# A change to a kernel

A Trainium2 kernel in Tile. Each change is traced through the code before it is run; then its result is given, and at the end why.

## The inputs

The reference program's inputs, by name, type and shape:

~~~text
x: float32 [8, 64, 64, 256]
L0_conv_w_qkv: float32 [256, 512]
L0_conv_b_qkv: float32 [512]
L0_conv_dw_kernel: float32 [3, 3, 256, 1]
L0_conv_dw_bias: float32 [256]
L0_conv_w_out: float32 [256, 256]
L0_conv_b_out: float32 [256]
L1_conv_wf: float32 [256, 32]
L1_conv_bf: float32 [32]
L1_conv_uf: float32 [1, 32]
L1_conv_wg: float32 [256, 32]
L1_conv_bg: float32 [32]
L1_conv_ug: float32 [1, 32]
L1_conv_wh: float32 [256, 32]
L1_conv_bh: float32 [32]
L1_conv_uh: float32 [1, 32]
L1_conv_wv: float32 [32, 256]
L1_conv_bv: float32 [256]
L1_conv_uv: float32 [1, 256]
L1_conv_gamma: float32 [1]
~~~

## The kernel

This version passes the check below.

~~~python
from collections import defaultdict, deque
from contextlib import ExitStack
from functools import cache, partial
from types import SimpleNamespace
import concourse.bass as bass
import concourse.tile as tile
from concourse import mybir
from concourse._compat import with_exitstack
from concourse.masks import make_identity
F32 = mybir.dt.float32
I32 = mybir.dt.int32
AF = mybir.ActivationFunctionType
ALU = mybir.AluOpType
AX = mybir.AxisListType
P = 128
C = 256
H = W = 64
N = H * W
TB = 512
NB = N // TB
D = 32
NQ = P // D
L2_EPS = 1e-12
SUM_MAX, SUM_MIN = 1e20, 1e-20
def quad(r):
    return slice(r * D, (r + 1) * D)
class Task:
    def __init__(self, pieces, cost=0.0, due=0, needs=(), ready=0):
        self.pieces, self.cost, self.due = deque(pieces), cost, due
        self.needs, self.ready = list(needs), ready
        self.done, self.blockers = None, ()
    def can_start(self, t):
        return t >= self.ready and all(
            n.done is not None and n.done + lag <= t for n, lag in self.needs
        )
class Flow:
    def __init__(self, base, fill):
        self.base, self.fill = base, fill
        self.t = 0
        self.first, self.fixed = defaultdict(list), defaultdict(list)
        self.waiting = ([], [])
        self.open = None
        self.behind = 0.0
        self.held = None
    def at(self, t, piece, lane=0, cost=0.0):
        self.fixed[t].append((piece, lane, cost))
    def before_values(self, t, piece):
        self.first[t].append(piece)
    def add(self, lane, task):
        self.waiting[lane].append(task)
        return task
    def piece(self, task):
        task.pieces.popleft()()
        if not task.pieces:
            task.done = self.t
            for lane in self.waiting:
                if task in lane:
                    lane.remove(task)
            if self.open is task:
                self.open = None
    def require(self, *tasks):
        for task in tasks:
            if task.done is not None:
                continue
            if task.blockers:
                self.require(*task.blockers)
            elif task in self.waiting[0] + self.waiting[1]:
                self.require(*(n for n, _ in task.needs))
                while task.done is None:
                    self.piece(task)
            else:
                assert False, "a fixed piece is needed before its step"
    def choose(self, lane):
        if lane == 0 and self.open is not None:
            return self.open
        tasks = [k for k in self.waiting[lane] if k.can_start(self.t)]
        return min(tasks, key=lambda k: k.due) if tasks else None
    def rate(self, lane):
        total, most = 0.0, 0.0
        for k in sorted(self.waiting[lane], key=lambda k: k.due):
            total += k.cost * len(k.pieces)
            most = max(most, total / max(1, k.due - self.t))
        return most
    def step(self, scores, values):
        spent = list(self.base) if scores else [0.0, 0.0]
        spent[1] += self.behind
        if scores:
            scores()
        for piece in self.first.pop(self.t, ()):
            piece()
        if self.held:
            self.held()
        self.held = values
        for piece, lane, cost in self.fixed.pop(self.t, ()):
            piece()
            spent[lane] += cost
        for lane in range(2):
            goal = max(self.fill[lane], spent[lane] + self.rate(lane))
            while True:
                task = self.choose(lane)
                if task is None or spent[lane] + task.cost / 2 > goal:
                    break
                if lane == 0:
                    self.open = task
                spent[lane] += task.cost
                self.piece(task)
        self.behind = max(0.0, spent[1] - self.fill[1])
        self.t += 1
    def drain(self):
        while self.waiting[0] or self.waiting[1] or self.fixed or self.first or self.held:
            self.step(None, None)
def product(nc, out, lhsT, rhs, start=True, stop=True):
    for r in range(lhsT.shape[1] // D):
        nc.tensor.matmul(out[quad(r), :], lhsT=lhsT[:, quad(r)], rhs=rhs, start=start, stop=stop)
@with_exitstack
def tile_attention_blocks(
    ctx: ExitStack,
    tc: tile.TileContext,
    xT: bass.AP,
    w_qkv: bass.AP,
    b_qkv: bass.AP,
    dw: bass.AP,
    dw_bias: bass.AP,
    w_out: bass.AP,
    b_out: bass.AP,
    wfgh: bass.AP,
    bfgh: bass.AP,
    ufgh: bass.AP,
    wv: bass.AP,
    bv: bass.AP,
    uv: bass.AP,
    gamma: bass.AP,
    out: bass.AP,
):
    nc = tc.nc
    B = xT.shape[0]
    PSUM = bass.MemoryType.PSUM
    const = ctx.enter_context(tc.tile_pool(name="const", bufs=1))
    ps_mm = ctx.enter_context(tc.tile_pool(name="ps_mm", bufs=2, space=PSUM))
    def mm_tile(name):
        return ps_mm.tile([P, TB], F32, tag="mm", name=name)
    ident = const.tile([P, P], F32, name="ident")
    make_identity(nc, ident)
    ones = const.tile([P, P], F32, name="ones")
    nc.gpsimd.memset(ones, 1.0)
    wqkv_sb = const.tile([P, 2, 2 * C], F32, name="wqkv_sb")
    nc.sync.dma_start(out=wqkv_sb, in_=w_qkv.rearrange("(k p) m -> p k m", p=P))
    bqkv_sb = const.tile([P, 4], F32, name="bqkv_sb")
    nc.sync.dma_start(out=bqkv_sb, in_=b_qkv)
    dw_sb = const.tile([P, 2, 9], F32, name="dw_sb")
    nc.scalar.dma_start(out=dw_sb, in_=dw)
    nc.vector.tensor_scalar_mul(dw_sb, dw_sb, 1.0 / 6.0)
    dwb_sb = const.tile([P, 2], F32, name="dwb_sb")
    nc.scalar.dma_start(out=dwb_sb, in_=dw_bias)
    wout_sb = const.tile([P, 2, C], F32, name="wout_sb")
    nc.scalar.dma_start(out=wout_sb, in_=w_out.rearrange("(k p) m -> p k m", p=P))
    nc.vector.tensor_scalar_mul(wout_sb, wout_sb, 1.0 / 6.0)
    wcomb = const.tile([P, 2, 3 * D], F32, name="wcomb")
    bcomb = const.tile([3 * D, 1], F32, name="bcomb")
    wv_sb = const.tile([P, C], F32, name="wv_sb")
    bias_o = const.tile([P, 2], F32, name="bias_o")
    def second_layer_weights():
        prep_ctx = ExitStack()
        prep = prep_ctx.enter_context(tc.tile_pool(name="prep", bufs=2))
        def rows(ap, n, name):
            t = prep.tile([P, n], F32, name=name, bufs=1)
            nc.scalar.dma_start(out=t, in_=ap.to_broadcast([P, n]))
            return t
        u_r = [rows(ufgh[z], D, f"u_r{z}") for z in range(3)]
        uv_r = rows(uv, C, "uv_r")
        gam = rows(gamma, 1, "gam")
        raw = prep.tile([P, 2, 3, D], F32, name="raw", bufs=1)
        for z in range(3):
            nc.scalar.dma_start(
                out=raw[:, :, z, :], in_=wfgh[z].rearrange("(k p) m -> p k m", p=P)
            )
        bout_c = prep.tile([P, 2], F32, name="bout_c", bufs=1)
        nc.scalar.dma_start(out=bout_c, in_=b_out)
        bv_c = prep.tile([P, 2], F32, name="bv_c", bufs=1)
        nc.scalar.dma_start(out=bv_c, in_=bv)
        b_raw = prep.tile([3 * D, 1], F32, name="b_raw", bufs=1)
        nc.scalar.dma_start(out=b_raw, in_=bfgh)
        wv_raw = prep.tile([P, C], F32, name="wv_raw", bufs=1)
        for r in range(NQ):
            nc.scalar.dma_start(out=wv_raw[quad(r), :], in_=wv)
        def rsqrt_of(total, name):
            t = prep.tile([P, 1], F32, tag="sn_t", name=f"{name}_t")
            nc.vector.tensor_scalar_max(t, total, L2_EPS)
            nc.scalar.activation(t, t, AF.Sqrt)
            r = prep.tile([P, 1], F32, tag="sn_r", name=f"{name}_r")
            nc.vector.reciprocal(r, t)
            return r
        def inv_sigma(name, w3, u_r, kp):
            kc, n = len(w3), w3[0].shape[1]
            prod = prep.tile([P, C], F32, tag="sn_p", name=f"{name}_p")
            pv = prod[:kp, : kc * n].rearrange("p (k n) -> p k n", k=kc)
            for k in range(kc):
                nc.vector.tensor_mul(pv[:, k, :], w3[k], u_r[:kp, :])
            a = prep.tile([P, 2], F32, tag="sn_a", name=f"{name}_a")
            nc.vector.tensor_reduce(a[:kp, :kc], pv, AX.X, ALU.add)
            a2 = prep.tile([P, 2], F32, tag="sn_a2", name=f"{name}_a2")
            nc.vector.tensor_mul(a2[:kp, :kc], a[:kp, :kc], a[:kp, :kc])
            pa = mm_tile(f"{name}_pa")
            nc.tensor.matmul(
                pa[:, :kc], lhsT=ones[:kp, :], rhs=a2[:kp, :kc], start=True, stop=True
            )
            ss = prep.tile([P, 1], F32, tag="sn_s", name=f"{name}_s")
            nc.vector.tensor_reduce(ss, pa[:, :kc], AX.X, ALU.add)
            ra = rsqrt_of(ss, f"{name}_a")
            va = prep.tile([P, 2], F32, tag="sn_v", name=f"{name}_v")
            nc.vector.tensor_scalar_mul(va[:kp, :kc], a[:kp, :kc], ra[:kp])
            vb = prep.tile([P, 2, P], F32, tag="sn_vb", name=f"{name}_vb")
            for k in range(kc):
                nc.vector.tensor_scalar_mul(vb[:kp, k, :], ones[:kp, :], va[:kp, k : k + 1])
            pb = mm_tile(f"{name}_pb")
            for k in range(kc):
                nc.tensor.matmul(
                    pb[:, :n], lhsT=vb[:kp, k, :], rhs=w3[k], start=(k == 0), stop=(k == kc - 1)
                )
            bs = prep.tile([P, C], F32, tag="sn_b", name=f"{name}_b")
            nc.vector.tensor_copy(bs[:, :n], pb[:, :n])
            nc.vector.tensor_mul(prod[:, :n], bs[:, :n], bs[:, :n])
            nc.vector.tensor_reduce(ss, prod[:, :n], AX.X, ALU.add)
            rb = rsqrt_of(ss, f"{name}_b")
            nc.vector.tensor_scalar_mul(prod[:, :n], bs[:, :n], rb)
            nc.vector.tensor_mul(prod[:, :n], prod[:, :n], bs[:, :n])
            sg = prep.tile([P, 1], F32, tag="sn_g", name=f"{name}_g")
            nc.vector.tensor_reduce(sg, prod[:, :n], AX.X, ALU.add)
            inv = prep.tile([P, 1], F32, tag="sn_i", name=f"{name}_i")
            nc.vector.reciprocal(inv, sg)
            return inv
        for z in range(3):
            inv = inv_sigma("fgh"[z], [raw[:, k, z, :] for k in range(2)], u_r[z], P)
            nc.vector.tensor_scalar_mul(raw[:, :, z, :], raw[:, :, z, :], inv)
        fgh = raw.rearrange("p k z d -> p k (z d)")
        woutT = prep.tile([P, 2, C], F32, name="woutT", bufs=1)
        for k in range(2):
            pt = mm_tile(f"wt_{k}")
            for m in range(2):
                nc.tensor.transpose(
                    pt[:, m * P : (m + 1) * P], wout_sb[:, m, k * P : (k + 1) * P], ident
                )
            nc.vector.tensor_copy(woutT[:, k, :], pt[:, :C])
        for m in range(2):
            pw = mm_tile(f"wc_{m}")
            for k in range(2):
                nc.tensor.matmul(
                    pw[:, : 3 * D],
                    lhsT=woutT[:, k, m * P : (m + 1) * P],
                    rhs=fgh[:, k, :],
                    start=(k == 0),
                    stop=(k == 1),
                )
            nc.vector.tensor_copy(wcomb[:, m, :], pw[:, : 3 * D])
        pb = mm_tile("bc")
        for k in range(2):
            nc.tensor.matmul(
                pb[: 3 * D, 0:1],
                lhsT=fgh[:, k, :],
                rhs=bout_c[:, k : k + 1],
                start=(k == 0),
                stop=(k == 1),
            )
        nc.vector.tensor_add(bcomb, pb[: 3 * D, 0:1], b_raw)
        inv = inv_sigma("v", [wv_raw[:D, :]], uv_r, D)
        nc.vector.tensor_scalar(wv_sb, wv_raw, inv, gam, ALU.mult, ALU.mult)
        nc.vector.scalar_tensor_tensor(bias_o, bv_c, gam, bout_c, ALU.mult, ALU.add)
        prep_ctx.close()
    second_layer_weights()
    seen = [const.tile([P, 3 * NB, TB // D], F32, name=f"seen{i}") for i in range(2)]
    for t in seen:
        nc.gpsimd.memset(t, 1.0)
    def attention(images, load_x, out_rows, exact):
        pools = ExitStack()
        sfx = "e" if exact else ""
        state = pools.enter_context(tc.tile_pool(name=f"state{sfx}", bufs=1))
        xpool = pools.enter_context(tc.tile_pool(name=f"xpool{sfx}", bufs=2))
        work = pools.enter_context(tc.tile_pool(name=f"work{sfx}", bufs=2))
        dram = pools.enter_context(
            tc.tile_pool(name=f"dram{sfx}", bufs=2, space=bass.MemoryType.DRAM)
        )
        ptp = pools.enter_context(tc.tile_pool(name=f"ptp{sfx}", bufs=2 if exact else 3))
        ps_sc = pools.enter_context(tc.tile_pool(name=f"ps_sc{sfx}", bufs=1, space=PSUM))
        ps_av = pools.enter_context(tc.tile_pool(name=f"ps_av{sfx}", bufs=1, space=PSUM))
        qv = state.tile([P, NB, TB], F32, name="qv")
        kv = state.tile([P, NB, TB], F32, name="kv")
        act = [state.tile([P, 2, TB], F32, name=f"act{i}") for i in range(NB)]
        f4 = state.tile([P, NB, P], F32, name="f4")
        gq = state.tile([P, 2, TB], F32, name="gq")
        h_sb = state.tile([P, N // P, D], F32, name="h_sb")
        def sc_tile(name):
            return ps_sc.tile([P, NQ, TB], F32, tag="sc", name=name)
        def weights_of(sc, name, scale):
            pt = ptp.tile([P, NQ, TB], F32, tag="pt", name=name)
            nc.scalar.activation(pt, sc, AF.Exp, scale=scale)
            return pt
        def reciprocals(pz, rt, name):
            zt = work.tile([P, TB], F32, tag="zt", name=f"zt_{name}", bufs=1)
            nc.vector.transpose(zt, pz)
            z = zt.rearrange("p (b j) -> p b j", j=D)[:, :, 0]
            nc.vector.reciprocal(rt, z)
            rr = work.tile([P, TB], F32, tag="rr", name=f"rr_{name}", bufs=1)
            nc.vector.transpose(
                rr.rearrange("p (b j) -> p b j", j=D),
                rt.unsqueeze(2).to_broadcast([P, TB // D, D]),
            )
            return rr
        def negated_rows(negm, name):
            pm = mm_tile(f"pm_{name}")
            for r in range(NQ):
                for c in range(4):
                    nc.tensor.matmul(
                        pm[r * D : r * D + 1, c * P : (c + 1) * P],
                        lhsT=negm[:, c, r : r + 1],
                        rhs=ident,
                        start=True,
                        stop=True,
                    )
            nm = work.tile([P, TB], F32, tag="nm", name=f"nm_{name}", bufs=2)
            for r in range(NQ):
                row = slice(r * D, r * D + 1)
                nc.vector.tensor_copy(nm[row, :], pm[row, :])
            return nm
        def image(b):
            hv, qh, kh, kn, xt, vs, part = {}, {}, {}, {}, {}, {}, {}
            @cache
            def recs():
                return work.tile([P, 3 * NB, TB // D], F32, tag="recs", name=f"recs_{b}")
            def note():
                for t, op in zip(seen, (ALU.max, ALU.min)):
                    nc.vector.tensor_tensor(t, t, recs(), op)
            def load(i):
                xt[i] = xpool.tile([P, 2, TB], F32, tag="x", name=f"x_{b}_{i}")
                nc.sync.dma_start(out=xt[i], in_=load_x(b, i))
            def project(i, m, k):
                if k == 0:
                    part[i, m] = mm_tile(f"pq_{b}_{i}_{m}")
                pq = part[i, m]
                product(
                    nc, pq, wqkv_sb[:, k, m * P : (m + 1) * P], xt[i][:, k, :], k == 0, k == 1
                )
                if k == 0:
                    return
                bias = bqkv_sb[:, m : m + 1]
                if m == 0:
                    qh[i] = work.tile([P, TB], F32, tag="qh", name=f"qh_{b}_{i}")
                    nc.scalar.activation(qh[i], pq, AF.Identity, bias=bias)
                elif m == 1:
                    for wq in range(2):
                        nc.scalar.activation(
                            qv.rearrange("p n (j i q) -> p n j i q", j=4, q=2)[
                                :, :, :, i * 8 : (i + 1) * 8, wq
                            ],
                            pq.rearrange("p (i n q j) -> p n j i q", i=8, n=NB, q=2)[
                                :, :, :, :, wq
                            ],
                            AF.Identity,
                            bias=bias,
                        )
                elif m == 2:
                    kh[i] = work.tile([P, TB], F32, tag="kh", name=f"kh_{b}_{i}")
                    nc.scalar.activation(kh[i], pq, AF.Identity, bias=bias)
                else:
                    kn[i] = work.tile([P, TB], F32, tag="kn", name=f"kn_{b}_{i}", bufs=1)
                    nc.scalar.activation(kn[i], pq, AF.Identity, bias=bias)
                    nc.scalar.activation(
                        kv.rearrange("p n (r i w) -> p n r i w", r=NB, w=8)[:, :, i],
                        pq.rearrange("p (i n w) -> p n i w", i=8, n=NB),
                        AF.Identity,
                        bias=bias,
                    )
            def swish(i, half):
                k = (kn if half else kh)[i]
                t = work.tile([P, TB], F32, tag="relu", name=f"kt_{b}_{i}_{half}")
                nc.vector.tensor_scalar(t, k, 3.0, -3.0, ALU.min, ALU.max)
                v = state.tile(
                    [P, 10, W + 2], F32, tag=f"hv{half}", name=f"hv_{b}_{i}_{half}",
                    bufs=NB if half else 3,
                )
                hv[i, half] = v
                nc.gpsimd.memset(v[:, :, 0:1], 0.0)
                nc.gpsimd.memset(v[:, :, W + 1 : W + 2], 0.0)
                if i == 0:
                    nc.gpsimd.memset(v[:, 0, :], 0.0)
                if i == NB - 1:
                    nc.gpsimd.memset(v[:, 9, :], 0.0)
                nc.vector.scalar_tensor_tensor(
                    v[:, 1:9, 1 : W + 1],
                    t.rearrange("p (r w) -> p r w", w=W), 3.0,
                    k.rearrange("p (r w) -> p r w", w=W), ALU.add, ALU.mult,
                )
                if i:
                    before = hv[i - 1, half]
                    nc.gpsimd.tensor_copy(before[:, 9, 1 : W + 1], v[:, 1, 1 : W + 1])
                    nc.gpsimd.tensor_copy(v[:, 0, 1 : W + 1], before[:, 8, 1 : W + 1])
            def conv(i, half, taps):
                o = act[i][:, half, :].rearrange("p (r w) -> p r w", w=W)
                for tap in taps:
                    src = hv[i, half][:, tap // 3 : tap // 3 + 8, tap % 3 : tap % 3 + W]
                    wt = dw_sb[:, half, tap : tap + 1]
                    if tap == 0:
                        nc.scalar.activation(
                            o, src, AF.Identity, bias=dwb_sb[:, half : half + 1], scale=wt
                        )
                    else:
                        nc.vector.scalar_tensor_tensor(o, src, wt, o, ALU.mult, ALU.add)
            def sources(kind, i):
                return (qv[:, i, :], kv[:, i, :]) if kind else (qh[i], kh[i])
            def values(kind, i):
                k = sources(kind, i)[1]
                pt = mm_tile(f"pv_{b}_{kind}_{i}")
                for c in range(4):
                    cols = slice(c * P, (c + 1) * P)
                    product(nc, pt[:, cols], k[:, cols], ident)
                vs[kind, i] = work.tile([P, 4, P], F32, tag="vs", name=f"vs_{b}_{kind}_{i}")
                nc.scalar.copy(vs[kind, i], pt.rearrange("p (c d) -> p c d", c=4))
            def window_unit(kind, i):
                nm = f"{b}_{'hv'[kind]}{i}"
                u = {}
                def maxima():
                    q, k = sources(kind, i)
                    negm = work.tile([P, 4, NQ], F32, tag="negm", name=f"negm_{nm}")
                    for c in range(4):
                        sc = sc_tile(f"sm_{nm}_{c}")
                        for r in range(NQ):
                            nc.tensor.matmul(
                                sc[:, r, :], lhsT=q[quad(r), c * P : (c + 1) * P],
                                rhs=k[quad(r), :], start=True, stop=True,
                            )
                        nc.vector.tensor_reduce(negm[:, c, :], sc, AX.X, ALU.max, negate=True)
                    u["nm"] = negated_rows(negm, nm)
                def scores(c):
                    q, k = sources(kind, i)
                    if exact and c == 0:
                        maxima()
                    sc = sc_tile(f"s_{nm}_{c}")
                    for r in range(NQ):
                        nc.tensor.matmul(
                            sc[:, r, :], lhsT=k[quad(r), c * P : (c + 1) * P],
                            rhs=q[quad(r), :], start=True, stop=not exact,
                        )
                        if exact:
                            row = slice(r * D, r * D + 1)
                            nc.tensor.matmul(
                                sc[:, r, :], lhsT=ones[row, :], rhs=u["nm"][row, :],
                                start=False, stop=True,
                            )
                    u[c] = weights_of(sc, f"p_{nm}_{c}", D**-0.5)
                def weighted(c):
                    if c == 0:
                        u["num"] = ps_av.tile([P, TB], F32, tag="num", name=f"num_{nm}")
                    for r in range(NQ):
                        nc.tensor.matmul(
                            u["num"][quad(r), :], lhsT=vs[kind, i][:, c, quad(r)],
                            rhs=u[c][:, r, :], start=(c == 0), stop=(c == 3),
                        )
                def add():
                    u["acc"] = work.tile([P, NQ, TB], F32, tag="acc", name=f"acc_{nm}", bufs=1)
                    nc.vector.tensor_add(u["acc"], u.pop(0), u.pop(1))
                def sums(z):
                    if z == "acc":
                        u["sum"] = ps_av.tile([P, TB], F32, tag="sum", name=f"sum_{nm}")
                    pt = u.pop(z)
                    for r in range(NQ):
                        nc.tensor.matmul(
                            u["sum"][quad(r), :], lhsT=ones[:, :D], rhs=pt[:, r, :],
                            start=(z == "acc"), stop=(z == 3),
                        )
                def release():
                    u["num_sb"] = work.tile(
                        [P, TB], F32, tag="nums" if kind else "ctxh", name=f"nums_{nm}"
                    )
                    nc.scalar.copy(u["num_sb"], u["num"])
                def norm():
                    num = u["num_sb"]
                    rr = reciprocals(u["sum"], recs()[:, kind * NB + i, :], nm)
                    nc.vector.tensor_mul(num, num, rr)
                    u["ctx"] = num
                    if kind:
                        u["ctx"] = work.tile([P, NQ, P], F32, tag="shuf", name=f"shuf_{nm}")
                        via = dram.tile([P, NQ, P], F32, tag="via", name=f"via_{nm}")
                        nc.sync.dma_start(out=via, in_=num.rearrange("p (j c) -> p j c", j=4))
                        for j in range(4):
                            nc.sync.dma_start(
                                out=u["ctx"][quad(j), :, :],
                                in_=via.rearrange("(r d) j c -> d j r c", d=D)[:, j],
                            )
                def context():
                    a = act[i][:, kind, :]
                    t = work.tile([P, TB], F32, tag="tmp", name=f"tmp_{nm}", bufs=1)
                    if kind:
                        def view(ap):
                            return ap.rearrange("p (s h m) -> p h s m", s=8, h=4)
                        nc.vector.tensor_tensor(
                            view(t),
                            u["ctx"].rearrange("p h (s m) -> p h s m", s=8),
                            view(a),
                            ALU.add,
                        )
                    else:
                        nc.vector.tensor_add(t, u["ctx"], a)
                    r = work.tile([P, TB], F32, tag="relu", name=f"ct_{nm}")
                    nc.vector.tensor_scalar(r, t, 3.0, 0.0, ALU.add, ALU.max)
                    nc.vector.scalar_tensor_tensor(a, r, 6.0, t, ALU.min, ALU.mult)
                return SimpleNamespace(
                    steps=4, scores=scores, weighted=weighted, add=add, sums=sums,
                    release=release, norm=norm, context=context,
                )
            def next_layer(i):
                st = {}
                def project_fgh(k):
                    if k == 0:
                        st["pf"] = mm_tile(f"pf_{b}_{i}")
                    pf = st["pf"]
                    product(nc, pf, wcomb[:, k, :], act[i][:, k, :], k == 0, k == 1)
                    if k == 0:
                        return
                    t = work.tile([P, TB], F32, tag="fgh", name=f"fgh_{b}_{i}", bufs=1)
                    st["t"] = t
                    nc.scalar.activation(t[: 3 * D, :], pf[: 3 * D, :], AF.Identity, bias=bcomb)
                    for r in range(NQ):
                        nc.sync.dma_start(
                            out=f4[quad(r), i, :], in_=t[quad(0), r * P : (r + 1) * P]
                        )
                    nc.sync.dma_start(out=gq[quad(i % NQ), i // NQ, :], in_=t[quad(1), :])
                def turn_h():
                    ph = mm_tile(f"ph_{b}_{i}")
                    for c in range(4):
                        nc.tensor.transpose(
                            ph[:, c * D : (c + 1) * D],
                            st["t"][quad(2), c * P : (c + 1) * P],
                            ident[quad(2), quad(2)],
                        )
                    nc.vector.tensor_copy(
                        h_sb[:, i * 4 : (i + 1) * 4, :],
                        ph[:, : 4 * D].rearrange("p (c d) -> p c d", d=D),
                    )
                return project_fgh, turn_h
            def global_unit(j):
                nm = f"{b}_l{j}"
                u = {}
                def queries():
                    u["g"] = work.tile([P, TB], F32, tag="g4", name=f"g4_{nm}")
                    for r in range(NQ):
                        nc.sync.dma_start(
                            out=u["g"][quad(r), :], in_=gq[quad(j % NQ), j // NQ, :]
                        )
                def maxima():
                    m = work.tile([P, 4, 2, NQ], F32, tag="max", name=f"max_{nm}")
                    for c in range(4):
                        for z in range(2):
                            sc = sc_tile(f"sm_{nm}_{c}_{z}")
                            for r in range(NQ):
                                nc.tensor.matmul(
                                    sc[:, r, :],
                                    lhsT=u["g"][quad(r), c * P : (c + 1) * P],
                                    rhs=f4[quad(r), z * 4 : (z + 1) * 4, :],
                                    start=True, stop=True,
                                )
                            nc.vector.tensor_reduce(m[:, c, z, :], sc, AX.X, ALU.max)
                    one = work.tile([P, 4], F32, tag="max1", name=f"max1_{nm}")
                    nc.vector.tensor_reduce(
                        one, m.rearrange("p c z r -> p c (z r)"), AX.X, ALU.max, negate=True
                    )
                    negm = work.tile([P, 4, NQ], F32, tag="negm", name=f"negm_{nm}")
                    nc.vector.tensor_copy(negm, one.unsqueeze(2).to_broadcast([P, 4, NQ]))
                    u["nm"] = negated_rows(negm, nm)
                def scores(c):
                    if exact and c == 0:
                        maxima()
                    sc = sc_tile(f"s_{nm}_{c}")
                    for r in range(NQ):
                        nc.tensor.matmul(
                            sc[:, r, :], lhsT=f4[quad(r), c, :], rhs=u["g"][quad(r), :],
                            start=True, stop=not exact,
                        )
                        if exact:
                            row = slice(r * D, r * D + 1)
                            nc.tensor.matmul(
                                sc[:, r, :], lhsT=ones[row, :], rhs=u["nm"][row, :],
                                start=False, stop=True,
                            )
                    u[c] = weights_of(sc, f"p_{nm}_{c}", 1.0)
                def weighted(c):
                    if c == 0:
                        u["num"] = ps_av.tile([P, TB], F32, tag="num", name=f"num_{nm}")
                    for r in range(NQ):
                        nc.tensor.matmul(
                            u["num"][quad(r), :], lhsT=h_sb[:, c * 4 + r, :], rhs=u[c][:, r, :],
                            start=(c == 0), stop=(c == NB - 1),
                        )
                def add(c):
                    if c == 1:
                        u["acc"] = work.tile([P, NQ, TB], F32, tag="acc", name=f"acc_{nm}", bufs=1)
                        nc.vector.tensor_add(u["acc"], u.pop(0), u.pop(1))
                    else:
                        nc.vector.tensor_add(u["acc"], u["acc"], u.pop(c))
                def release():
                    u["num_sb"] = work.tile([P, TB], F32, tag="nums", name=f"nums_{nm}")
                    nc.scalar.copy(u["num_sb"], u["num"])
                def fold():
                    acc = u["acc"]
                    nc.vector.tensor_add(acc[:, 0:2, :], acc[:, 0:2, :], acc[:, 2:4, :])
                    nc.vector.tensor_add(acc[:, 0, :], acc[:, 0, :], acc[:, 1, :])
                def sums():
                    u["sum"] = ps_av.tile([P, TB], F32, tag="sum", name=f"sum_{nm}")
                    product(nc, u["sum"], ones, u["acc"][:, 0, :])
                def norm():
                    rr = reciprocals(u["sum"], recs()[:, 2 * NB + j, :], nm)
                    nc.vector.tensor_mul(u["num_sb"], u["num_sb"], rr)
                    if j == NB - 1 and not exact:
                        note()
                def result(m, k):
                    if k == 0:
                        u["po"] = mm_tile(f"po_{nm}_{m}")
                    po = u["po"]
                    cols = slice(m * P, (m + 1) * P)
                    product(
                        nc,
                        po,
                        wv_sb[:, cols] if k == 2 else wout_sb[:, k, cols],
                        u["num_sb"] if k == 2 else act[j][:, k, :],
                        k == 0,
                        k == 2,
                    )
                    if k == 2:
                        ot = work.tile([P, TB], F32, tag="ot", name=f"ot_{nm}_{m}")
                        nc.scalar.activation(ot, po, AF.Identity, bias=bias_o[:, m : m + 1])
                        nc.sync.dma_start(out=out_rows(b, m)[:, j * TB : (j + 1) * TB], in_=ot)
                return SimpleNamespace(
                    steps=NB, queries=queries, scores=scores, weighted=weighted, add=add,
                    release=release, fold=fold, sums=sums, norm=norm, result=result,
                )
            return SimpleNamespace(
                load=load, project=project, swish=swish, conv=conv, values=values,
                next_layer=next_layer, h=[window_unit(0, i) for i in range(NB)],
                v=[window_unit(1, i) for i in range(NB)], l=[global_unit(j) for j in range(NB)],
            )
        PROD, ADD, FOLD, NORM, SWISH, TAPS, CONTEXT = 0.86, 2.3, 1.95, 2.5, 1.15, 1.5, 1.9
        flow = Flow(base=(1.95, 0.0), fill=(3.35, 3.2))
        ims = [image(b) for b in images]
        units, t = [], 0
        def place(u):
            nonlocal t
            u.t = t
            units.append(u)
            t += u.steps
        place(ims[0].h[0])
        for n, im in enumerate(ims):
            for u in im.h[1:] + im.v:
                place(u)
            if n + 1 < len(ims):
                place(ims[n + 1].h[0])
            elif exact:
                place(SimpleNamespace(steps=12, scores=lambda c: None, weighted=lambda c: None))
            for u in im.l:
                place(u)
        before = {id(u): units[k - 1] for k, u in enumerate(units)}
        def fixed_piece(t, piece, lane=0, cost=0.0):
            task = Task([piece])
            def run():
                piece()
                task.done = flow.t
            flow.at(t, run, lane, cost)
            return task
        for u in units:
            e = u.t + u.steps
            if hasattr(u, "fold"):
                for c in range(1, NB):
                    flow.at(u.t + c + 1, partial(u.add, c), 1, ADD)
                u.released = fixed_piece(e, partial(lambda u: (u.must(), u.release()), u))
                flow.at(e, u.fold, 1, FOLD)
                flow.at(e + 2, u.sums, 0, PROD)
                u.normed = fixed_piece(e + 3, u.norm, 1, NORM)
            elif hasattr(u, "add"):
                flow.at(u.t + 2, u.add, 1, ADD)
                for c, z in ((3, "acc"), (4, 2), (5, 3)):
                    flow.at(u.t + c, partial(u.sums, z), 0, PROD)
                u.released = fixed_piece(e, partial(lambda u: (u.must(), u.release()), u))
                u.normed = fixed_piece(
                    e + 2, partial(lambda u: (u.must_norm(), u.norm()), u), 1, NORM
                )
            u.must = u.must_norm = u.must_scores = u.must_values = lambda: None
            u.must_step = lambda c: None
        done = Task([])
        done.done = -100
        loads = []
        def load(im, i, *tasks):
            k = len(loads)
            loads.append(tasks)
            loaded = Task([])
            for task in tasks:
                task.needs.append((loaded, 2))
            def start():
                im.load(i)
                loaded.done = flow.t
            if k < 2:
                start()
                loaded.done = -2
                return
            loaded.blockers = loads[k - 2]
            left = list(loads[k - 2])
            def after(task, last):
                def run():
                    last()
                    left.remove(task)
                    if not left:
                        start()
                return run
            for task in left:
                task.pieces[-1] = after(task, task.pieces[-1])
        def project_task(im, i, m, due, ready, needs=()):
            pieces = [partial(im.project, i, m, k) for k in range(2)]
            return flow.add(0, Task(pieces, PROD, due, needs, ready))
        for n, im in enumerate(ims):
            last = ims[n - 1] if n else None
            h, v, l = im.h, im.v, im.l
            near, far, sw, cv = {}, {}, {}, {}
            v0 = v[0].t
            def near_tasks(i):
                u = h[i]
                ready = max(0, before[id(u)].t if u.t else 0)
                needs = [(sw[i - 2, 0], 1), (im.pv[0, i - 2], 1)] if i > 1 else []
                for m in (0, 2):
                    near[i, m] = project_task(im, i, m, u.t - 1, ready, needs)
            def far_tasks(i):
                for m in (1, 3):
                    needs = [(sw[i - 1, 1], 1)] if m == 3 and i else []
                    if last:
                        ready, due = last.l[i].t, last.l[i].t + 8
                    else:
                        ready, due = 0, h[i].t
                    far[i, m] = project_task(im, i, m, due, ready, needs)
            def swish_task(i, half):
                if half:
                    needs = [(far[i, 3], 1)]
                    due = (last.l[i].t + 10) if last else h[i].t + 6
                else:
                    needs = [(near[i, 2], 1)]
                    if i > 2:
                        needs.append((cv[i - 3, 0], 0))
                    due = h[i].t + 2
                sw[i, half] = flow.add(1, Task([partial(im.swish, i, half)], SWISH, due, needs))
            def conv_task(i, half):
                needs = [(sw[min(i + 1, NB - 1), half], 2)]
                if last:
                    needs += [(k, 0) for k in last.results[i]]
                due = (h[i].t + 7) if half == 0 else v[i].t + 7
                taps = ((0, 1, 2), (3, 4), (5, 6), (7, 8))
                pieces = [partial(im.conv, i, half, k) for k in taps]
                cv[i, half] = flow.add(1, Task(pieces, TAPS, due, needs))
            im.pv = {}
            def values_task(kind, i):
                u = (v if kind else h)[i]
                ready = before[id(u)].t + 1 if u.t else 0
                needs = [(near[i, 2], 1)] if kind == 0 else [(far[k, 3], 2) for k in range(NB)]
                im.pv[kind, i] = flow.add(
                    0, Task([partial(im.values, kind, i)], PROD, u.t, needs, ready)
                )
            im.near, im.far, im.sw, im.cv = near, far, sw, cv
            for i in range(NB):
                near_tasks(i)
                values_task(0, i)
                far_tasks(i)
                for half in range(2):
                    swish_task(i, half)
                if i:
                    for half in range(2):
                        conv_task(i - 1, half)
            for half in range(2):
                conv_task(NB - 1, half)
            for i in range(NB):
                values_task(1, i)
            context = {}
            for kind, us in enumerate((h, v)):
                for i, u in enumerate(us):
                    lag = 3 if kind else 1
                    context[kind, i] = flow.add(
                        1,
                        Task(
                            [u.context], CONTEXT, u.t + (11 if kind else 9),
                            [(cv[i, kind], 0), (u.normed, lag)],
                        ),
                    )
            pf, turned = {}, {}
            for i in range(NB):
                project_fgh, turn_h = im.next_layer(i)
                turned[i] = Task([turn_h])
                def last_half(i=i, project_fgh=project_fgh, turned=turned):
                    if i:
                        flow_first(turned[i - 1])
                    project_fgh(1)
                    flow.before_values(flow.t + 1, partial(flow_first, turned[i]))
                def flow_first(task):
                    if task.done is None:
                        flow.piece(task)
                due = min(v[i].t + 14, l[0].t + i - 2)
                needs = [(context[0, i], 1), (context[1, i], 1)]
                pf[i] = flow.add(0, Task([partial(project_fgh, 0), last_half], PROD, due, needs))
            im.results = {}
            for j, u in enumerate(l):
                im.results[j] = [
                    flow.add(
                        0,
                        Task(
                            [partial(u.result, m, k) for k in range(3)], PROD,
                            u.t + u.steps + (7 if j < NB - 1 else 8), [(u.normed, 1)],
                        ),
                    )
                    for m in range(2)
                ]
                queries = Task([])
                u.asked = queries
                def ask(u=u, j=j, pf=pf):
                    if u.asked.done is None:
                        flow.require(pf[j])
                        u.queries()
                        u.asked.done = flow.t
                u.ask = ask
                at = l[j - 1].t + 2 if j else u.t - 3
                flow.at(max(at, 0), ask)
            for i in range(NB):
                def h_scores(i=i, near=near):
                    flow.require(near[i, 0], near[i, 2])
                h[i].must_scores = h_scores
                v[i].must_scores = lambda far=far: flow.require(*far.values())
                v[i].must_values = lambda i=i, pv=im.pv: flow.require(pv[1, i])
                h[i].must_values = lambda i=i, pv=im.pv: flow.require(pv[0, i])
                if i > 1:
                    h[i].must = lambda i=i, context=context: flow.require(context[0, i - 2])
                    v[i].must_norm = lambda i=i, context=context: flow.require(context[1, i - 2])
                    l[i].must = lambda i=i, im=im: flow.require(*im.results[i - 2])
                def l_step(c, pf=pf, turned=turned, u=l[i]):
                    u.ask()
                    flow.require(pf[c])
                    if turned[c].done is None:
                        flow.piece(turned[c])
                l[i].must_step = l_step
        def order_loads():
            for n, im in enumerate(ims):
                if n == 0:
                    for i in range(NB):
                        load(im, i, im.near[i, 0], im.near[i, 2], im.far[i, 1], im.far[i, 3])
                else:
                    for i in range(1, NB):
                        load(im, i, im.near[i, 0], im.near[i, 2])
                if n + 1 < len(ims):
                    nxt = ims[n + 1]
                    load(nxt, 0, nxt.near[0, 0], nxt.near[0, 2])
                    for i in range(NB):
                        load(nxt, i, nxt.far[i, 1], nxt.far[i, 3])
        def unit_scores(u, c):
            if c == 0:
                u.must_scores()
            u.must_step(c)
            u.scores(c)
        def unit_values(u, c):
            if c == 0:
                u.must_values()
            u.weighted(c)
        with tc.manual_schedule():
            order_loads()
            for u in units:
                for c in range(u.steps):
                    assert flow.t == u.t + c
                    flow.step(partial(unit_scores, u, c), partial(unit_values, u, c))
            flow.drain()
        pools.close()
    xv = xT.rearrange("b (k p) n -> b p k n", p=P)
    ov = out.rearrange("(b m p) n -> b m p n", m=2, p=P)
    attention(
        range(B),
        lambda b, i: xv[b, :, :, i * TB : (i + 1) * TB],
        lambda b, m: ov[b, m],
        exact=False,
    )
    check = ctx.enter_context(tc.tile_pool(name="check", bufs=1))
    lim = check.tile([P, 2], F32, name="lim")
    nc.vector.tensor_reduce(lim[:, 0:1], seen[0], AX.XY, ALU.max)
    nc.vector.tensor_reduce(lim[:, 1:2], seen[1], AX.XY, ALU.min)
    nc.vector.tensor_single_scalar(lim[:, 0:1], lim[:, 0:1], SUM_MAX, ALU.is_le)
    nc.vector.tensor_single_scalar(lim[:, 1:2], lim[:, 1:2], SUM_MIN, ALU.is_ge)
    good = mm_tile("good")
    nc.tensor.matmul(good[0:1, 0:2], lhsT=ones[:, 0:1], rhs=lim, start=True, stop=True)
    total = check.tile([1, 1], F32, name="total")
    nc.vector.tensor_reduce(total, good[0:1, 0:2], AX.X, ALU.add)
    flag = check.tile([1, 1], I32, name="flag")
    nc.vector.tensor_copy(flag, total)
    fine = nc.values_load(flag[0:1, 0:1], min_val=0, max_val=2 * P)
    with tc.If(fine < 2 * P):
        with tc.For_i(0, B) as b:
            attention(
                [b],
                lambda b, i: xT[bass.ds(b, 1)].rearrange("o (k p) n -> p (o k) n", p=P)[
                    :, :, i * TB : (i + 1) * TB
                ],
                lambda b, m: out[bass.ds(b * C + m * P, P), :],
                exact=True,
            )
def kernel(**inputs):
    import numpy as np
    import concourse.bacc as bacc
    from concourse.bass_utils import run_bass_kernel_spmd
    a = {k.split("_", 2)[-1] if k != "x" else k: np.asarray(v) for k, v in inputs.items()}
    B = a["x"].shape[0]
    def columns(v, n):
        return v.reshape(n, P).T
    laid = {
        "xT": a["x"].reshape(B, N, C).transpose(0, 2, 1),
        "w_qkv": a["w_qkv"],
        "b_qkv": columns(a["b_qkv"], 4),
        "dw": a["dw_kernel"].reshape(9, 2, P).transpose(2, 1, 0),
        "dw_bias": columns(a["dw_bias"], 2),
        "w_out": a["w_out"],
        "b_out": columns(a["b_out"], 2),
        "wfgh": np.stack([a["wf"], a["wg"], a["wh"]]),
        "bfgh": np.concatenate([a["bf"], a["bg"], a["bh"]]).reshape(3 * D, 1),
        "ufgh": np.stack([a["uf"], a["ug"], a["uh"]]),
        "wv": a["wv"],
        "bv": columns(a["bv"], 2),
        "uv": a["uv"],
        "gamma": a["gamma"].reshape(1, 1),
    }
    nc = bacc.Bacc("TRN2", target_bir_lowering=False, num_devices=1)
    arrays, args = {}, []
    for name, v in laid.items():
        v = np.ascontiguousarray(v)
        arrays[f"in_{name}"] = v
        args.append(
            nc.dram_tensor(f"in_{name}", v.shape, mybir.dt.from_np(v.dtype), kind="ExternalInput").ap()
        )
    args.append(nc.dram_tensor("out_0", (B * C, N), F32, kind="ExternalOutput").ap())
    with tile.TileContext(nc) as tc:
        tile_attention_blocks(tc, *args)
    r = run_bass_kernel_spmd(nc, [arrays], core_ids=[0])
    out = np.asarray(r.results[0]["out_0"]).reshape(B, C, N)
    return np.ascontiguousarray(out.transpose(0, 2, 1)).reshape(B, H, W, C)
~~~

## The check

Each version is built for the chip and then run in the instruction-level simulator with its race detector on. The run must end, and the outputs must be finite and agree with the reference within bounds. A version can fail by a data race, a semaphore race, a deadlock, NaN or inf, wrong values, a read of memory that it has not written, or a refusal by the build. The simulator fills memory that was never written with NaN and refuses most reads of bytes that still belong to an earlier tile. Tile gives a tile its slot at its first write; tiles of one tag take their slots in the order in which the code first writes them, while other ready work may be reordered; a deadlock over slots is found when the kernel is built.

## Change 1, to the kernel above

~~~diff
--- before.py
+++ after.py
@@ -24,6 +24,7 @@
 SUM_MAX, SUM_MIN = 1e20, 1e-20
 def quad(r):
     return slice(r * D, (r + 1) * D)
+PROD, ADD, FOLD, NORM, SWISH, TAPS, CONTEXT = 0.86, 2.3, 1.95, 2.5, 1.15, 1.5, 1.9
 class Task:
     def __init__(self, pieces, cost=0.0, due=0, needs=(), ready=0):
         self.pieces, self.cost, self.due = deque(pieces), cost, due
@@ -40,7 +41,7 @@
         self.first, self.fixed = defaultdict(list), defaultdict(list)
         self.waiting = ([], [])
         self.open = None
-        self.behind = 0.0
+        self.spare = self.behind = 0.0
         self.held = None
     def at(self, t, piece, lane=0, cost=0.0):
         self.fixed[t].append((piece, lane, cost))
@@ -75,9 +76,11 @@
             return self.open
         tasks = [k for k in self.waiting[lane] if k.can_start(self.t)]
         return min(tasks, key=lambda k: k.due) if tasks else None
-    def rate(self, lane):
+    def rate(self):
         total, most = 0.0, 0.0
-        for k in sorted(self.waiting[lane], key=lambda k: k.due):
+        for k in sorted(self.waiting[0], key=lambda k: k.due):
+            if not k.can_start(self.t):
+                continue
             total += k.cost * len(k.pieces)
             most = max(most, total / max(1, k.due - self.t))
         return most
@@ -95,7 +98,9 @@
             piece()
             spent[lane] += cost
         for lane in range(2):
-            goal = max(self.fill[lane], spent[lane] + self.rate(lane))
+            goal = self.fill[lane]
+            if lane == 0:
+                goal = max(goal + self.spare, spent[lane] + self.rate())
             while True:
                 task = self.choose(lane)
                 if task is None or spent[lane] + task.cost / 2 > goal:
@@ -104,6 +109,7 @@
                     self.open = task
                 spent[lane] += task.cost
                 self.piece(task)
+        self.spare = min(max(self.spare + self.fill[0] - spent[0], -PROD / 2), PROD / 2)
         self.behind = max(0.0, spent[1] - self.fill[1])
         self.t += 1
     def drain(self):
@@ -279,7 +285,7 @@
         dram = pools.enter_context(
             tc.tile_pool(name=f"dram{sfx}", bufs=2, space=bass.MemoryType.DRAM)
         )
-        ptp = pools.enter_context(tc.tile_pool(name=f"ptp{sfx}", bufs=2 if exact else 3))
+        ptp = pools.enter_context(tc.tile_pool(name=f"ptp{sfx}", bufs=3))
         ps_sc = pools.enter_context(tc.tile_pool(name=f"ps_sc{sfx}", bufs=1, space=PSUM))
         ps_av = pools.enter_context(tc.tile_pool(name=f"ps_av{sfx}", bufs=1, space=PSUM))
         qv = state.tile([P, NB, TB], F32, name="qv")
@@ -636,8 +642,7 @@
                 next_layer=next_layer, h=[window_unit(0, i) for i in range(NB)],
                 v=[window_unit(1, i) for i in range(NB)], l=[global_unit(j) for j in range(NB)],
             )
-        PROD, ADD, FOLD, NORM, SWISH, TAPS, CONTEXT = 0.86, 2.3, 1.95, 2.5, 1.15, 1.5, 1.9
-        flow = Flow(base=(1.95, 0.0), fill=(3.35, 3.2))
+        flow = Flow(base=(1.95, 0.0), fill=(3.25, 3.3))
         ims = [image(b) for b in images]
         units, t = [], 0
         def place(u):
@@ -727,7 +732,7 @@
                 for m in (1, 3):
                     needs = [(sw[i - 1, 1], 1)] if m == 3 and i else []
                     if last:
-                        ready, due = last.l[i].t, last.l[i].t + 8
+                        ready, due = last.l[i].t, last.l[i].t + 9
                     else:
                         ready, due = 0, h[i].t
                     far[i, m] = project_task(im, i, m, due, ready, needs)
@@ -804,7 +809,7 @@
                         0,
                         Task(
                             [partial(u.result, m, k) for k in range(3)], PROD,
-                            u.t + u.steps + (7 if j < NB - 1 else 8), [(u.normed, 1)],
+                            u.t + u.steps + 9, [(u.normed, 1)],
                         ),
                     )
                     for m in range(2)
~~~

### Trace

1. Hunks in order:
 - `PROD, ADD, ...` move to module level with the same values.
 - `Flow` gains `self.spare`.
 - `rate` loses its `lane` argument, reads `waiting[0]` and skips tasks that cannot start.
 - The goal in `step` changes: lane 1 is bounded by `fill[1]` alone, and lane 0 gains `spare`.
 - `spare` is updated and clamped to ±0.43.
 - Pool `ptp{sfx}`, tag `pt` ([128, 4, 512] F32), has `bufs=3` also when `exact`.
 - `fill` becomes (3.25, 3.3).
 - `far` due goes from +8 to +9.
 - `result` due goes to `u.t + u.steps + 9`.
 No operand shape or PSUM tag changes.

2. Names. `PROD` is used in `step` and in `attention`. The module assignment runs before either is called. `rate()` has one caller, which passes nothing. `fill[0]` and `spent[0]` are floats. This closes.

3. Does the new filling loop end? In `drain`, `step(None, None)` starts from `spent = [0.0, 0.0]` plus `behind`. With `fill[0]` 3.25 and `spare` at its low -0.43, the lane 0 goal is at least 2.82. The first test is 0 + 0.43 > 2.82, false, so a ready task runs. In lane 1, `behind` falls by 3.3 per step when nothing is spent, so TAPS at 1.5/2 soon fits. The trace-time loop ends.

4. Can a delayed task reach a consumer too late, now that lane 1 has no deadline rate? Consumers pull by `flow.require`:
 - `h[i]` at c=0 requires `near[i, 0]` and `near[i, 2]`. These need `sw[i-2, 0]`, which needs `cv[i-5, 0]`, and `require` recurses over `needs` before running pieces.
 - `release` of `h[i]` requires `context[0, i-2]`, which needs `cv[i-2, 0]` and `u.normed` at e(i-2)+2. That step is e(i)-6, so the fixed norm is done.
 - `v[i].must_norm` requires `context[1, i-2]`, and its norm ran eight steps earlier.
 - `l[i].must` at e(i) requires `results[i-2]`, whose norm ran at e(i-2)+3 = e(i)-13.
 The assertion `a fixed piece is needed before its step` is not reached on these paths.

5. Last trip of the global side: `l_step` with c=7 in `l[0]` at l[0].t+7 requires `pf[7]`, hence `context[1, 7]`, hence the norm of `v[7]` at v[7].t+6. Between `v[7]` and `l[0]` stands the next `h[0]` (4 steps), a 12-step placeholder when `exact`, or nothing for the last image. Even with nothing, l[0].t = v[7].t+4, so step l[0].t+7 is v[7].t+11. First trip: `ask` for j=0 at l[0].t-3 needs only `context[1, 0]`, long normed. This closes.

6. Could later results let an activation block be overwritten? Image n+1 writes `act[i]` in `conv`, and `conv_task` adds `(k, 0) for k in last.results[i]`. The read `act[j][:, k, :]` is issued before the overwrite. Tile tracks the tile access and inserts the wait. `nums` has two slots and `must` runs `results[i-2]` before the third `release`. The due changes cannot remove those edges.

7. Could `far` at +9 corrupt `qv`, `kv` or `kn`? Its earliest start is still `last.l[i].t`, after every v score. `kn` has one slot, and far 3 of i needs `sw[i-1, 1]` done. The early side is untouched and the late side is pulled by `flow.require(*far.values())`. This closes.

8. `ptp` at three buffers when exact. A tile is 4*512*4 = 8192 B per partition, so the growth is 8192 B. The first `attention` closes its pools, but `const` and `check` stay open. Does the exact pass still fit? The Trainium skill (SBUF) gives 224 KiB less 16 KiB of descriptor scratch, about 208 KiB = 212992 B.

9. Bytes per partition, each padded to 32.
 - `const`: ident 512, ones 512, wqkv 4096, bqkv 32, dw 96, dwb 32, wout 2048, wcomb 768, bcomb 32, wv 1024, bias_o 32, seen 2*1536 = 3072. Sum 12256. `prep` is closed.
 - `state`: qv 16384, kv 16384, act 8*4096 = 32768, f4 4096, gq 4096, h_sb 4096, hv0 3*2656 = 7968, hv1 8*2656 = 21248. Sum 107040.
 - `xpool`: 2*4096 = 8192.
 - `work`, common tags: zt 2048, rr 2048, recs 3072, qh 4096, kh 4096, kn 2048, relu 4096, vs 4096, acc 8192, nums 4096, ctxh 4096, shuf 4096, tmp 2048, fgh 2048, g4 4096, ot 4096. Sum 58368.

10. Fast pass: 12256 + 107040 + 8192 + 58368 + 3*8192 = 210432 B. It fits under about 208 KiB with about 2,400 B left, consistent with the passing code.

11. Exact pass: `negated_rows` adds `nm` at 2*2048 = 4096, and `maxima` adds `negm` 2*64 = 128, `max` 2*128 = 256 and `max1` 2*32 = 64, so 4544 in all. `check` holds lim, total and flag, 96 B. With two `pt` buffers the sum is 210432 - 8192 + 4544 + 96 = 206880, which fits. With three it is 215072 B, 2080 B above 212992. Without padding hv drops 176 B and the small tiles some 250 B more, not enough to close the gap.

12. Does a false `fine < 2 * P` avoid this? The `tc.If` body is traced and allocated at build whatever the flag is at run time. The exact pools must be placed beside `const` and `check`. The overflow stands on every input.

13. PSUM: `mm` 2 banks, `sc` [P, 4, 512] F32 4 banks, `num` and `sum` 1 each, 8 in all, unchanged.

14. Weighing: the scheduler edits close through `require` and `needs`. The exact branch's third `pt` buffer pushes the total to 215072 B against 212992 B, certain at build and met before any run. The remaining doubt is the exact usable size, which the skill gives as approximate. The forecast is a refusal for lack of SBUF space.

Verdict before the run: the build refuses it (chance of passing: 10 in 100).

### Result

The version was refused by the build.

~~~text
ValueError: Not enough space for pool "ptpe" with 24 kb per partition, max_allocated=0 in MemoryType.SB. There was 21.8125 kb per partition left
  Pool allocated at kernel.py:288
  line 939, in kernel: tile_attention_blocks(tc, *args)
~~~

## Trying a fix

Steps 8 to 11 found it: "ptpe" at `bufs=3` asks 24 kb with 21.8125 kb left, 2240 B short. A repair must free that in the exact pass; there `recs` has an unused second slot (1536 B) and `nm` an unneeded one (2048 B).

~~~diff
--- before.py
+++ after.py
@@ -323,5 +323,5 @@
                         stop=True,
                     )
-            nm = work.tile([P, TB], F32, tag="nm", name=f"nm_{name}", bufs=2)
+            nm = work.tile([P, TB], F32, tag="nm", name=f"nm_{name}", bufs=1)
             for r in range(NQ):
                 row = slice(r * D, r * D + 1)
@@ -332,5 +332,8 @@
             @cache
             def recs():
-                return work.tile([P, 3 * NB, TB // D], F32, tag="recs", name=f"recs_{b}")
+                return work.tile(
+                    [P, 3 * NB, TB // D], F32, tag="recs", name=f"recs_{b}",
+                    bufs=1 if exact else 2,
+                )
             def note():
                 for t, op in zip(seen, (ALU.max, ALU.min)):
~~~

The edits free 3584 B against 2240 B, so `ptpe` keeps three slots with 1344 B over. The exact pass holds one image, hence one `recs`. A unit's `nm` is written after the previous unit's last score matmuls are issued, so one slot cannot close a cycle. Restoring two `pt` slots would risk one: `must_norm` may pull a late tap 0 behind a blocked `Exp`. What remains is a hidden fault of the new piece order. Chance of passing: 85 in 100.

The patched version passed the check.

The patched version passed, so the build placed `ptpe` with three slots; it was not run on a chip. The patch cures the fault and keeps every line of the change. It gives up `nm`'s second slot, which adds no new order between units: a unit's `maxima` writes the one `sc` slot only after the previous unit's last `Exp` has read it, so the new `nm` already follows the last read of the old one. `recs` loses nothing. Neither saving was tested alone, nor was the suspected cycle with two `pt` slots. `seen`, unused by the exact pass yet held in `const`, was another place.

## Why change 1 failed

All pools open at one time must fit together in the usable bytes of a partition, a limit taken from the Trainium skill's SBUF page and settled by the build. Before the change, `bufs=2 if exact else 3` protected these lines: the smaller `pt` pool paid for the tags that only the exact pass creates. The patch pays for the third slot from `nm` and `recs` instead.

On a chip. The build refuses this version, so no program exists and nothing reaches a chip.

The trace in hindsight. The forecast was right. Steps 8 to 12 decided it. Their counts put 190496 B before `ptpe`, which implies 22496 B left; the message gives 22336 B, so 160 B stay unexplained by the printed code. The trace's 2080 B shortage is really 2240 B, which settles its doubt about whether the pool fits.

Step 5 is false in "needs only `context[1, 0]`": `pf[0]` also needs `context[0, 0]`, whose norm is earlier. Step 7 is false for the first image in "Its earliest start is still `last.l[i].t`": there `ready` is 0. Step 4 is false in "That step is e(i)-6" for `i` = 2 of a later image: the `l` units of the image before stand between its `h[0]` and `h[1]`, so that norm is earlier still. None of these touches the space count. The refusal left the scheduler edits untested; the patched version passed with all of them in place, though no run tested one alone.

To carry over. When a change gives a branch-only pool the buffer count of the main pass, total SBUF for that branch separately, including tags only it creates and outer pools still open, since the branch is built even if it never runs.
